# First-group attention prologue: new PSUM home for one output projection and reordered work on four engines

A Trainium2 kernel in raw Bass, reviewed for correctness before it was run.

## The reference

~~~python
import numpy as np
import jax
import jax.numpy as jnp
def _softmax(x, axis=-1):
    return jax.nn.softmax(x, axis=axis)
def _gelu(x):
    return jax.nn.gelu(x, approximate=True)
def _silu(x):
    return jax.nn.silu(x)
def _sigmoid(x):
    return jax.nn.sigmoid(x)
def _layernorm(x, axis=-1, eps=1e-05):
    m = jnp.mean(x, axis=axis, keepdims=True)
    v = jnp.var(x, axis=axis, keepdims=True)
    return (x - m) / jnp.sqrt(v + eps)
def _scatter_add(tgt, idx, src, axis=0):
    return tgt.at[idx].add(src)
def _segment_sum(src, seg, n):
    return jax.ops.segment_sum(src, seg, n)
kernel_name = 'mk_cond_seq_d1_seqx_r8_c1e380'
def setup_inputs(seed: int=0):
    np.random.seed(seed)
    _w = jnp.asarray
    def _rec_inputs():
        import jax
        import jax.numpy as jnp
        _rk = jax.random.key(seed)
        x = -0.0003929 + 0.9999 * jax.random.normal(jax.random.fold_in(_rk, 1), (32, 32, 256), jnp.float32)
        _lenS = 32 - jax.random.randint(jax.random.fold_in(_rk, 7), (32,), 0, max(1, 32 // 4) + 1, jnp.int32)
        _lenS2 = 32 - jax.random.randint(jax.random.fold_in(_rk, 8), (32,), 0, max(1, 32 // 4) + 1, jnp.int32)
        pos_BxS = jnp.broadcast_to(jnp.arange(32, dtype=jnp.int32), (32, 32))
        cond_2048 = 0.00782532 + 1.00527 * jax.random.normal(jax.random.fold_in(_rk, 12), (32, 256), jnp.float32)
        return (x, pos_BxS, cond_2048)
    x, pos_BxS, cond_2048 = _rec_inputs()
    def _L0_cond_setup():
        import jax, jax.numpy as jnp
        import numpy as np
        HIDDEN, NQ, NKV, HD, INTER = (256, 8, 1, 32, 1024)
        B, S = (4, 256)
        EPS = 1e-06
        ROPE_BASE = 10000.0
        def ada_rms(x, t, w, tw):
            n = x * jax.lax.rsqrt(jnp.mean(jnp.square(x), axis=-1, keepdims=True) + EPS)
            scale = t @ tw.T
            return n * (w * (1.0 + scale))[:, None, :]
        def apply_rope(x, pos_ids):
            half = HD // 2
            inv_freq = 1.0 / ROPE_BASE ** (jnp.arange(0, HD, 2, dtype=jnp.float32) / HD)
            ang = pos_ids.astype(jnp.float32)[:, :, None] * inv_freq
            cos = jnp.concatenate([jnp.cos(ang), jnp.cos(ang)], axis=-1)[:, None]
            sin = jnp.concatenate([jnp.sin(ang), jnp.sin(ang)], axis=-1)[:, None]
            x1, x2 = (x[..., :half], x[..., half:])
            rot = jnp.concatenate([-x2, x1], axis=-1)
            return x * cos + rot * sin
        key = jax.random.key(seed)
        ks = jax.random.split(key, 12)
        f32 = jnp.float32
        inp = {'x': jax.random.normal(ks[0], (B, S, HIDDEN), f32), 'pos_ids': jnp.broadcast_to(jnp.arange(S, dtype=jnp.int32), (B, S)), 'time_emb': jax.random.normal(ks[1], (B, HIDDEN), f32), 'ln1_w': jnp.ones((HIDDEN,), f32), 'ln1_tw': jax.random.normal(ks[2], (HIDDEN, HIDDEN), f32) * 0.02, 'ln2_w': jnp.ones((HIDDEN,), f32), 'ln2_tw': jax.random.normal(ks[3], (HIDDEN, HIDDEN), f32) * 0.02, 'Wq': jax.random.normal(ks[4], (NQ * HD, HIDDEN), f32) * 0.02, 'Wk': jax.random.normal(ks[5], (NKV * HD, HIDDEN), f32) * 0.02, 'Wv': jax.random.normal(ks[6], (NKV * HD, HIDDEN), f32) * 0.02, 'Wo': jax.random.normal(ks[7], (HIDDEN, NQ * HD), f32) * 0.02, 'Wg': jax.random.normal(ks[8], (INTER, HIDDEN), f32) * 0.02, 'Wu': jax.random.normal(ks[9], (INTER, HIDDEN), f32) * 0.02, 'Wd': jax.random.normal(ks[10], (HIDDEN, INTER), f32) * 0.02}
        return inp
    _L0_cond_all = _L0_cond_setup()
    _L0_cond_in = {k: v for k, v in _L0_cond_all.items() if k in ('ln1_w', 'ln1_tw', 'ln2_w', 'ln2_tw', 'Wq', 'Wk', 'Wv', 'Wo', 'Wg', 'Wu', 'Wd')}
    del _L0_cond_all
    return {'x': x, 'pos_BxS': pos_BxS, 'cond_2048': cond_2048, 'L0_cond_ln1_w': _L0_cond_in['ln1_w'], 'L0_cond_ln1_tw': _L0_cond_in['ln1_tw'], 'L0_cond_ln2_w': _L0_cond_in['ln2_w'], 'L0_cond_ln2_tw': _L0_cond_in['ln2_tw'], 'L0_cond_Wq': _L0_cond_in['Wq'], 'L0_cond_Wk': _L0_cond_in['Wk'], 'L0_cond_Wv': _L0_cond_in['Wv'], 'L0_cond_Wo': _L0_cond_in['Wo'], 'L0_cond_Wg': _L0_cond_in['Wg'], 'L0_cond_Wu': _L0_cond_in['Wu'], 'L0_cond_Wd': _L0_cond_in['Wd']}
def reference(x, pos_BxS, cond_2048, L0_cond_ln1_w, L0_cond_ln1_tw, L0_cond_ln2_w, L0_cond_ln2_tw, L0_cond_Wq, L0_cond_Wk, L0_cond_Wv, L0_cond_Wo, L0_cond_Wg, L0_cond_Wu, L0_cond_Wd):
    import jax
    import jax.numpy as jnp
    def _L0_cond_ref(x, pos_ids, time_emb, ln1_w, ln1_tw, ln2_w, ln2_tw, Wq, Wk, Wv, Wo, Wg, Wu, Wd):
        import jax, jax.numpy as jnp
        import numpy as np
        HIDDEN, NQ, NKV, HD, INTER = (256, 8, 1, 32, 1024)
        B, S = (4, 256)
        EPS = 1e-06
        ROPE_BASE = 10000.0
        def ada_rms(x, t, w, tw):
            n = x * jax.lax.rsqrt(jnp.mean(jnp.square(x), axis=-1, keepdims=True) + EPS)
            scale = t @ tw.T
            return n * (w * (1.0 + scale))[:, None, :]
        def apply_rope(x, pos_ids):
            half = HD // 2
            inv_freq = 1.0 / ROPE_BASE ** (jnp.arange(0, HD, 2, dtype=jnp.float32) / HD)
            ang = pos_ids.astype(jnp.float32)[:, :, None] * inv_freq
            cos = jnp.concatenate([jnp.cos(ang), jnp.cos(ang)], axis=-1)[:, None]
            sin = jnp.concatenate([jnp.sin(ang), jnp.sin(ang)], axis=-1)[:, None]
            x1, x2 = (x[..., :half], x[..., half:])
            rot = jnp.concatenate([-x2, x1], axis=-1)
            return x * cos + rot * sin
        b, s, _ = x.shape
        g = NQ // NKV
        res = x
        h = ada_rms(x, time_emb, ln1_w, ln1_tw)
        q = (h @ Wq.T).reshape(b, s, NQ, HD).transpose(0, 2, 1, 3)
        k = (h @ Wk.T).reshape(b, s, NKV, HD).transpose(0, 2, 1, 3)
        v = (h @ Wv.T).reshape(b, s, NKV, HD).transpose(0, 2, 1, 3)
        q = apply_rope(q, pos_ids)
        k = apply_rope(k, pos_ids)
        qg = q.reshape(b, NKV, g, s, HD)
        scores = jnp.einsum('bkgsd,bktd->bkgst', qg, k) / jnp.sqrt(jnp.float32(HD))
        attn = jax.nn.softmax(scores, axis=-1)
        ctx = jnp.einsum('bkgst,bktd->bkgsd', attn, v)
        ctx = ctx.reshape(b, NQ, s, HD).transpose(0, 2, 1, 3).reshape(b, s, NQ * HD)
        x = res + ctx @ Wo.T
        res = x
        h = ada_rms(x, time_emb, ln2_w, ln2_tw)
        mlp = jax.nn.silu(h @ Wg.T) * (h @ Wu.T) @ Wd.T
        return res + mlp
    x = _L0_cond_ref(x, pos_BxS, cond_2048, L0_cond_ln1_w, L0_cond_ln1_tw, L0_cond_ln2_w, L0_cond_ln2_tw, L0_cond_Wq, L0_cond_Wk, L0_cond_Wv, L0_cond_Wo, L0_cond_Wg, L0_cond_Wu, L0_cond_Wd)
    return x
_drawn_inputs = setup_inputs
def setup_inputs(seed=0):
    import zlib
    import numpy as np
    out = dict(_drawn_inputs(seed))
    spreads = {'L0_cond_ln1_w': (1.0, 0.6), 'L0_cond_ln2_w': (1.0, 0.6)}
    factors = {'cond_2048': 2.988,
     'L0_cond_ln1_tw': 8.0,
     'L0_cond_ln2_tw': 3.164,
     'L0_cond_Wq': 8.0,
     'L0_cond_Wk': 8.0,
     'L0_cond_Wv': 2.803,
     'L0_cond_Wo': 2.87}
    for name, (base, spread) in spreads.items():
        noise = np.random.default_rng([zlib.crc32(name.encode()), seed]).standard_normal(out[name].shape)
        drawn = base * np.exp(spread * noise) if base else spread * noise
        out[name] = jnp.asarray(drawn.astype(out[name].dtype))
    for name, factor in factors.items():
        out[name] = (out[name] * factor).astype(out[name].dtype)
    return out
~~~

## The kernel before

This version passed the check below.

Parts that the change does not touch are left out, as marked.

~~~python
from contextlib import ExitStack
import numpy as np
import concourse.bass as bass
from concourse import mybir
F32 = mybir.dt.float32
F32R = mybir.dt.float32r
I32 = mybir.dt.int32
ALU = mybir.AluOpType
ACT = mybir.ActivationFunctionType
AX = mybir.AxisListType
P = 128
BATCH, SEQ, HIDDEN = 32, 32, 256
HEADS, HD, INTER = 8, 32, 1024
TOKENS = BATCH * SEQ
HALF = HD // 2
KH = HIDDEN // P
QK = (HEADS + 1) * HD
QKV = QK + HD
BPT = P // SEQ
TILES = TOKENS // P
CT = 2
GROUPS = TILES // CT
GT = CT * P
GB = CT * BPT
HG = HEADS // BPT
CHUNKS = INTER // P
VB = BPT * HD
GU = 2 * KH * P
EPS = 1e-6
ROPE_BASE = 10000.0
RING = 3
A_COND, A_TW1 = 0, KH * BATCH
A_COLS = A_TW1 + KH * HIDDEN
S_LN1, S_LN2 = 0, KH
S_MASK = S_LN2 + KH
S_FREQ = S_MASK + BPT
S_COLS = S_FREQ + HALF
B_ID, B_TW2 = 0, P
B_WO = B_TW2 + KH * HIDDEN
B_COLS = B_WO + HG * HIDDEN
TURN = 2 * np.pi
TURN_1 = 6.28125
TURN_2 = float(np.float32(TURN - TURN_1))
ROUNDER = 1.5 * 2**23
PI_32 = 3.1415925
def block_program(nc, xT, x_tok, pos, pack_s, pack_a, w_qkv, pack_b, w_gu, w_d, out):
    with ExitStack() as ctx:
        def sb(name, shape, dt=F32):
            return ctx.enter_context(nc.sbuf_tensor(name, shape, dt))
        def sem(name):
            return ctx.enter_context(nc.semaphore(name))
        xt = sb("xt", [P, GROUPS, KH, GT])
        xk = sb("xk", [P, TILES, HIDDEN])
        pos_sb = sb("pos_sb", [P, TILES], I32)
        small = sb("small", [P, S_COLS])
# ... lines 56 to 58 left out
        wgu = sb("wgu", [P, CHUNKS, GU])
        wd = sb("wd", [P, CHUNKS, HIDDEN])
        cond = pa[:, A_COND:A_TW1].rearrange("p (k b) -> p k b", k=KH)
        tw1 = pa[:, A_TW1:A_COLS].rearrange("p (k n) -> p k n", k=KH)
# ... lines 63 to 68 left out
        wgu_h, wgu_l = sb("wgu_h", [P, CHUNKS, GU], F32R), sb("wgu_l", [P, CHUNKS, GU], F32R)
        wd_h, wd_l = sb("wd_h", [P, CHUNKS, HIDDEN], F32R), sb("wd_l", [P, CHUNKS, HIDDEN], F32R)
        ang = sb("ang", [P, TILES, HALF])
        turns = sb("turns", [P, TILES, HALF])
# ... lines 73 to 78 left out
        mod_wide = sb("mod_wide", [P, KH, GT])
        blank = sb("blank", [P, HIDDEN])
        one = sb("one", [P, 1])
        primed = sb("primed", [P, 2])
# ... lines 83 to 86 left out
        sqT = sb("sqT", [P, CT, KH, P])
        sq1, sq2 = sb("sq1", [P, CT, HIDDEN]), sb("sq2", [P, CT, HIDDEN])
        ms1, rstd1 = (sb(n, [P, TILES]) for n in ("ms1", "rstd1"))
        rot_a = sb("rot_a", [P, CT, QK])
# ... lines 91 to 102 left out
        ms2, rstd2 = (sb(n, [P, TILES]) for n in ("ms2", "rstd2"))
        xn = sb("xn", [P, CT, HIDDEN])
        h2_h = sb("h2_h", [P, KH, GT], F32R)
        h2_l = sb("h2_l", [P, KH, GT], F32R)
# ... lines 107 to 110 left out
        ps_a = ctx.enter_context(nc.psum_tensor("ps_a", [P, CT, 512], F32))
        ps_s = ctx.enter_context(nc.psum_tensor("ps_s", [P, 512], F32))
        ps_t = ctx.enter_context(nc.psum_tensor("ps_t", [P, 512], F32))
        ps_gu = ctx.enter_context(nc.psum_tensor("ps_gu", [P, RING, 2, GT], F32))
        ps_d = ctx.enter_context(nc.psum_tensor("ps_d", [P, CT, HIDDEN], F32))
# ... lines 116 to 132 left out
        sqT_ready, msT_ps, msT_ready = sem("sqT_ready"), sem("msT_ps"), sem("msT_ready")
        ms1_ready, rstd1_ready = sem("ms1_ready"), sem("rstd1_ready")
        qkv_ready = [sem(f"qkv_ready{g}") for g in range(GROUPS)]
        qkv_copied = sem("qkv_copied")
        rotb_ready, rot_ready = sem("rotb_ready"), sem("rot_ready")
        late_b, late_a, late_v, late_qk = sem("late_b"), sem("late_a"), sem("late_v"), sem("late_qk")
        qk_ready, qkT_ready, kbd_ready, vbd_ready = sem("qk_ready"), sem("qkT_ready"), sem("kbd_ready"), sem("vbd_ready")
        scores_ready, top_ready, below_ready = sem("scores_ready"), sem("top_ready"), sem("below_ready")
        prob_ready, probT_ps, probT_ready = sem("prob_ready"), sem("probT_ps"), sem("probT_ready")
        ctx_ready, inv_ready, ctxn_ready, ctxT_ready = sem("ctx_ready"), sem("inv_ready"), sem("ctxn_ready"), sem("ctxT_ready")
        proj_ready, x2_ready = sem("proj_ready"), sem("x2_ready")
        ms2_ready, rstd2_ready = sem("ms2_ready"), sem("rstd2_ready")
        mod_wide_ready, mod_tok = sem("mod_wide_ready"), sem("mod_tok")
# ... lines 146 to 159 left out
            sp.dma_start(xt[:, 2], xT[:, 2]).then_inc(in_xt[2], 16)
            sp.dma_start(xt[:, 3], xT[:, 3]).then_inc(in_xt[3], 16)
            sp.dma_start(wgu[:, 0:2, :], w_gu[:, 0:2]).then_inc(in_wgu[0], 16)
            sp.dma_start(xk[:, 0:CT, :], x_tok[:, 0:CT]).then_inc(in_xk[0], 16)
            sp.dma_start(xt[:, 1], xT[:, 1]).then_inc(in_xt[1], 16)
            sp.dma_start(wgu[:, 2:4, :], w_gu[:, 2:4]).then_inc(in_wgu[1], 16)
            sp.dma_start(xk[:, CT:2 * CT, :], x_tok[:, CT:2 * CT]).then_inc(in_xk[1], 16)
            for n in range(2, 4):
                sp.dma_start(wgu[:, 2 * n:2 * n + 2, :], w_gu[:, 2 * n:2 * n + 2]).then_inc(in_wgu[n], 16)
            sp.dma_start(xk[:, 2 * CT:TILES, :], x_tok[:, 2 * CT:TILES]).then_inc(in_xk[2], 16)
            for n in range(2):
                sp.dma_start(wd[:, 4 * n:4 * n + 4, :], w_d[:, 4 * n:4 * n + 4]).then_inc(in_wd[n], 16)
            for g in range(GROUPS - 1):
                sp.wait_ge(final_ready, CT * (g + 1))
                sp.dma_start(out_v[:, bass.ds(g * CT, CT), :], xk[:, bass.ds(g * CT, CT), :]).then_inc(out_done, 16)
            for c in range(CT):
                t = TILES - CT + c
                sp.wait_ge(final_ready, t + 1)
                sp.dma_start(out_v[:, t, :], xk[:, t, :]).then_inc(out_done, 16)
            sp.wait_ge(out_done, 16 * (GROUPS - 1 + CT))
        def done(g, c, n):
            return g * CT + c + n
        def span(c, n, width):
            return slice(c * width, (c + n) * width)
        def bank_gu(n):
            return ps_gu[:, n].rearrange("p u t -> p (u t)")
        def bank_s(g, c, n):
            return bank_gu(0) if (g, c) == (0, 1) else ps_s[:, :]
        def bank_t(g, c, n):
            return ps_t[:, :]
        def bank_p(g, c):
            return (ps_s, ps_t)[c][:, 0:HIDDEN] if g else ps_s[:, span(c, 1, HIDDEN)]
        def bank_x(g, c):
            return (ps_s, ps_t)[c][:, 0:HIDDEN] if g else ps_t[:, span(c, 1, HIDDEN)]
        def bank_qkv(g, c):
            return (ps_a[:, c, :] if g < 2 else bank_gu(1 + c))[:, 0:QKV]
        bank_mod = ((ps_s[:, 0:P], ps_t[:, 0:P]), (bank_gu(0)[:, 0:P], bank_gu(0)[:, P:2 * P]))
        def bank_ms(c):
            return (ps_d[:, 0, 0:P], bank_gu(1)[:, 0:P])[c]
        sums = (ps_d[:, 0, :], ps_a[:, 1, 0:HIDDEN])
        def per_batch(m, g, c, n):
            return m[:, :, bass.ds(g * GB + c * BPT, n * BPT)].unsqueeze(3).broadcast_to([P, KH, n * BPT, SEQ])
        def by_batch(ap, c, n):
            return ap[:, :, span(c, n, P)].rearrange("p k (b s) -> p k b s", s=SEQ)
        def modulate_tiles(engine, g, c, n):
            return engine.tensor_tensor(by_batch(hx[:, g], c, n), by_batch(xt[:, g], c, n), per_batch(mod[0], g, c, n),
                                        ALU.mult)
        def split_products(pe, ps, lhs_h, lhs_l, rhs_h, rhs_l, first, last):
            pe.matmul(ps, lhs_h, rhs_h, start=first, stop=False)
            pe.matmul(ps, lhs_h, rhs_l, start=False, stop=False)
            return pe.matmul(ps, lhs_l, rhs_h, start=False, stop=last)
        @block.tensor
        def _(pe):
            def norm_scale(n):
                w, loaded = ((tw1, in_pa), (tw2, in_pb))[n]
                pe.wait_ge(loaded, 16)
                for f in range(KH):
                    for k in range(KH):
                        mm = pe.matmul(bank_mod[n][f].rearrange("p (r b) -> p r b", b=BATCH), w[:, k, span(f, 1, P)],
                                       cond[:, k, :].unsqueeze(1).broadcast_to([P, P // BATCH, BATCH]),
                                       start=(k == 0), stop=(k == KH - 1))
                    mm.then_inc(mod_ps, 1)
            def warm(n, width=HIDDEN):
                for _ in range(n):
                    pe.matmul(ps_d[:, 0, 0:width], blank[:, 0:P], blank[:, 0:width], start=True, stop=True)
# ... lines 225 to 231 left out
            def mean_square(c):
# ... lines 233 to 236 left out
                mm.then_inc(msT_ps, 1)
            def qkv(g, c, k):
                if k == 0:
                    if g == 0:
# ... lines 241 to 253 left out
                if k == KH - 1:
                    mm.then_inc(qkv_ready[g], 1)
            def scores(g, c0, n):
                if g:
                    pe.wait_ge(x2_ready, CT * g)
                    pe.wait_ge(h2_lo, CT * g)
                elif c0:
                    pe.wait_ge(mod_wide_ready, 1)
                else:
                    pe.wait_ge(mod_ready[0], 1)
                pe.wait_ge(kbd_ready, done(g, c0, n))
                pe.wait_ge(qkT_ready, done(g, c0, n))
                for c in range(c0, c0 + n):
                    for j in range(HG):
                        mm = pe.matmul(bank_s(g, c0, n)[:, span(c * HG + j, 1, P)], qkT[:, c, span(j, 1, P)],
                                       kbd[:, c].rearrange("p b t -> p (b t)"), start=True, stop=True)
                mm.then_inc(scores_ready, n)
            def turn_probs(g, c, n):
                pe.wait_ge(prob_ready, done(g, c, n))
                if g:
                    pe.wait_ge(h2_lo, CT * g)
                elif c:
                    pe.wait_ge(probT_ready, c)
                else:
                    pe.wait_ge(mod_ready[0], 1)
                for i in range(c * HG, (c + n) * HG):
                    mm = pe.transpose(bank_t(g, c, n)[:, span(i, 1, P)], prob[:, span(i, 1, P)], ident)
                mm.then_inc(probT_ps, n)
            def context(g, c, n):
                pe.wait_ge(probT_ready, done(g, c, n))
                pe.wait_ge(vbd_ready, done(g, c, n))
                pe.wait_ge(ones_ready, 1)
                if g:
                    pe.wait_ge(ctxn_ready, CT * g)
                if g > 1:
                    pe.wait_ge(final_ready, CT * (g - 1))
                else:
                    pe.wait_ge(qk_ready, done(g, c, n))
                for i in range(c * HG, (c + n) * HG):
                    mm = pe.matmul(ctx_ps[:, i, 0:VB + BPT], probT[:, span(i, 1, P)], vbd[:, i // HG, :],
                                   start=True, stop=True)
                mm.then_inc(ctx_ready, n)
            def project(g, c0, n):
                pe.wait_ge(ctxT_ready, done(g, c0, n))
                pe.wait_ge(below_ready, done(g, c0, n))
                pe.wait_ge(probT_ready, done(g, c0, n))
                if g == 0 and c0:
                    pe.wait_ge(x2_ready, c0)
                for c in range(c0, c0 + n):
                    for j in range(HG):
                        mm = pe.matmul(bank_p(g, c), ctxT[:, c * HG + j, :], wo[:, j, :],
                                       start=(j == 0), stop=(j == HG - 1))
                    mm.then_inc(proj_ready, 1)
            def turn_x(g, c0, n):
                pe.wait_ge(xn_ready, done(g, c0, n))
                if g:
                    pe.wait_ge(x2_ready, done(g, c0, n))
                else:
                    pe.wait_ge(probT_ready, CT)
                    if c0:
                        pe.wait_ge(h2_lo, c0)
                for c in range(c0, c0 + n):
                    for k in range(KH):
                        mm = pe.transpose(bank_x(g, c)[:, span(k, 1, P)], xn[:, c, span(k, 1, P)], ident)
                    mm.then_inc(xnT_ps, 1)
            def gate_up(g, m, c=0, n=CT):
                pe.wait_ge(h2_hi, done(g, c, n))
                if g == 0:
                    pe.wait_ge(wgu_hi, m + 1)
                    pe.wait_ge(wgu_lo, m + 1)
                slot = g * CHUNKS + m
                if slot == 0:
                    pe.wait_ge(below_ready, CT)
                if slot in (1, 2):
                    pe.wait_ge(qkv_copied, CT + slot)
                if slot >= RING:
                    pe.wait_ge(hf_ready, slot - RING + 1)
                cols = span(c, n, P)
                for part in range(2):
                    for step, (w, h) in enumerate(((wgu_h, h2_h), (wgu_l, h2_h), (wgu_h, h2_l))):
                        if part == 0 and step == 2 and m == 0:
                            pe.wait_ge(h2_lo, done(g, c, n))
                        for k in range(KH):
                            mm = pe.matmul(ps_gu[:, slot % RING, part, cols], w[:, m, span(part * KH + k, 1, P)],
                                           h[:, k, cols], start=(step == 0 and k == 0),
                                           stop=(step == 2 and k == KH - 1))
                if c + n == CT:
                    mm.then_inc(gu_ready, 1)
            def down(g, c, m0, m1):
                if m0 == 0 and c == 0 and g:
                    pe.wait_ge(final_ready, CT * g)
                for m in range(m0, m1):
                    pe.wait_ge(wd_hi, m // 4 + 1)
                    pe.wait_ge(wd_lo, m // 2 + 1)
                    pe.wait_ge(hf_hi, g * CHUNKS + m + 1)
                    pe.wait_ge(hf_lo, g * CHUNKS + m + 1)
                    sl = slice(c * P, (c + 1) * P)
                    mm = split_products(pe, sums[c], hf_h[:, m, sl], hf_l[:, m, sl], wd_h[:, m, :], wd_l[:, m, :],
                                        m == 0, m == CHUNKS - 1)
                if m1 == CHUNKS:
                    mm.then_inc(down_ready, 1)
            pe.wait_ge(blank_ready, 1)
            warm(3)
            norm_scale(0)
            pe.wait_ge(blank_ready, 2)
            mean_square(0)
            qkv(0, 0, 0)
            mean_square(1)
            qkv(0, 0, 1)
            qkv(0, 1, 0)
            qkv(0, 1, 1)
            norm_scale(1)
            qkv(2, 0, 0)
            scores(0, 0, 1)
            qkv(2, 0, 1)
            qkv(2, 1, 0)
            scores(0, 1, 1)
            turn_mod()
            turn_probs(0, 0, 1)
            qkv(2, 1, 1)
            context(0, 0, 1)
            turn_probs(0, 1, 1)
            qkv(3, 0, 0)
            context(0, 1, 1)
            qkv(3, 0, 1)
            project(0, 0, 1)
            qkv(3, 1, 0)
            project(0, 1, 1)
            qkv(3, 1, 1)
            qkv(1, 0, 0)
            turn_x(0, 0, 1)
            qkv(1, 0, 1)
            qkv(1, 1, 0)
            qkv(1, 1, 1)
            turn_x(0, 1, 1)
            gate_up(0, 0)
            gate_up(0, 1)
            scores(1, 0, CT)
            gate_up(0, 2)
            gate_up(0, 3)
            turn_probs(1, 0, CT)
            gate_up(0, 4)
            context(1, 0, CT)
            gate_up(0, 5)
            gate_up(0, 6)
            project(1, 0, CT)
            gate_up(0, 7)
            down(0, 0, 0, 4)
            down(0, 1, 0, 3)
            turn_x(1, 0, CT)
            down(0, 0, 4, 7)
            down(0, 1, 3, 7)
            down(0, 0, 7, CHUNKS)
            down(0, 1, 7, CHUNKS)
            for g in range(1, GROUPS - 1):
                a = g + 1
                gate_up(g, 0)
                gate_up(g, 1)
                scores(a, 0, CT)
                for m in range(2, 5):
                    gate_up(g, m)
                turn_probs(a, 0, CT)
                gate_up(g, 5)
                context(a, 0, CT)
# ... lines 418 to 435 left out
        def _(dve):
# ... lines 437 to 481 left out
            def raw(g, c):
                return bank_qkv(g, c)
            def rotate_b(g, c):
                dve.wait_ge(qkv_ready[g], c + 1)
                if g:
                    dve.wait_ge(qk_ready, CT * (g - 1) + c + 1)
                else:
                    dve.wait_ge(sin_ready, 2)
                dve.wait_ge(rstd1_ready, done(g, c, 1))
# ... lines 491 to 525 left out
            def turn_qk(g, c, n):
                if g > 1:
                    dve.wait_ge(late_qk, g - 1)
                else:
                    dve.wait_ge(qk_ready, done(g, c, n))
                if g:
# ... lines 532 to 540 left out
            def turn_k(g, c):
                dve.wait_ge(qk_ready, done(g, c, 1))
                if g:
                    dve.wait_ge(scores_ready, done(g - 1, c, 1))
                else:
                    dve.wait_ge(kbd_zero, 1)
                for b in range(BPT):
# ... lines 548 to 550 left out
            def by_row(ap):
                return ap.rearrange("p (n t) -> p n t", t=SEQ)
            def take_max(g, c, n):
                dve.wait_ge(scores_ready, done(g, c, n))
                s = by_row(bank_s(g, c, n)[:, span(c, n, HG * P)])
                t = top[:, span(c, n, HG * BPT)]
                dve.tensor_reduce(t, s, AX.X, ALU.max).then_inc(top_ready, n)
            def take_below(g, c, n):
                rows = n * HG * BPT
                s = by_row(bank_s(g, c, n)[:, span(c, n, HG * P)])
# ... lines 561 to 564 left out
                dve.tensor_tensor(by_row(below[:, span(c, n, HG * P)]), s, t.unsqueeze(2).broadcast_to([P, rows, SEQ]),
                                  ALU.subtract).then_inc(below_ready, n)
            def invert(g, c, n):
                ns = span(c, n, HG)
                dve.wait_ge(ctx_ready, done(g, c, n))
                dve.reciprocal(inv[:, ns, :], ctx_ps[:, ns, VB:VB + BPT]).then_inc(inv_ready, n)
            def normalise(g, c, n):
                ns = span(c, n, HG)
                dve.wait_ge(inv_ready, done(g, c, n))
                dve.tensor_tensor(ctxn[:, span(c, n, HG * P)].rearrange("p (n b d) -> p n b d", b=BPT, d=HD),
                                  ctx_ps[:, ns, 0:VB].rearrange("p n (b d) -> p n b d", d=HD),
                                  inv[:, ns, :].unsqueeze(3).broadcast_to([P, n * HG, BPT, HD]),
                                  ALU.mult).then_inc(ctxn_ready, n)
            def turn_ctx(g, c, n):
                dve.wait_ge(ctxn_ready, done(g, c, n))
                if g:
# ... lines 581 to 583 left out
            def add_attention(g, c):
                dve.wait_ge(proj_ready, done(g, c, 1))
                if g:
                    dve.wait_ge(ms1_ready, CT * g)
                else:
                    dve.wait_ge(in_xk[0], 16)
                x = xk[:, g * CT + c, :]
                dve.tensor_tensor(x, bank_p(g, c), x, ALU.add).then_inc(x2_ready, 1)
            def squares_2(c):
                dve.wait_ge(x2_ready, c + 1)
                dve.tensor_tensor_reduce(out=sq2[:, c, :], in0=xk[:, c, :], in1=xk[:, c, :], scale=1.0 / HIDDEN,
                                         scalar=EPS, op0=ALU.mult, op1=ALU.add,
                                         accum_out=ms2[:, c:c + 1]).then_inc(ms2_ready, 1)
            def normed_x2(c):
                dve.wait_ge(rstd2_ready, c + 1)
                dve.wait_ge(mod_tok, 1)
# ... lines 600 to 615 left out
                n = g * CHUNKS + m
                dve.wait_ge(th_ready, n + 1)
                if n >= RING:
                    dve.wait_ge(hf_ready, n - RING + 1)
                dve.scalar_tensor_tensor(out=sg[:, n % RING], in0=th[:, n % RING], scalar=1.0,
                                         in1=ps_gu[:, n % RING, 0, :], op0=ALU.add, op1=ALU.mult).then_inc(sg_ready, 1)
            def hidden(g, m):
                n = g * CHUNKS + m
                dve.wait_ge(sg_ready, n + 1)
                if g:
                    dve.wait_ge(hf_lo, n - CHUNKS + 1)
                dve.tensor_tensor(hf[:, m], sg[:, n % RING], ps_gu[:, n % RING, 1, :], ALU.mult).then_inc(hf_ready, 1)
            def finish(g, c):
                t = g * CT + c
                dve.wait_ge(down_ready, t + 1)
                dve.scalar_tensor_tensor(out=xk[:, t, :], in0=sums[c], scalar=0.5, in1=xk[:, t, :],
                                         op0=ALU.mult, op1=ALU.add).then_inc(final_ready, 1)
            angles()
            dve.tensor_copy(vbd[:, :, VB:VB + BPT], mask.unsqueeze(1).broadcast_to([P, CT, BPT])).then_inc(ones_ready, 1)
            rotate_b(0, 0)
            rotate_a(0, 0)
            add_rotation(0, 0)
            turn_qk(0, 0, 1)
            spread_k(0, 0)
            rotate_b(0, 1)
            rotate_a(0, 1)
            add_rotation(0, 1)
            turn_qk(0, 1, 1)
            spread_k(0, 1)
            take_max(0, 0, 1)
            take_below(0, 0, 1)
            spread_v(0, 0)
            spread_v(0, 1)
            take_max(0, 1, 1)
            take_below(0, 1, 1)
            invert(0, 0, 1)
            normalise(0, 0, 1)
            turn_ctx(0, 0, 1)
            invert(0, 1, 1)
            normalise(0, 1, 1)
            add_attention(0, 0)
            turn_ctx(0, 1, 1)
            squares_2(0)
            normed_x2(0)
            add_attention(0, 1)
            squares_2(1)
            rotate_b(1, 0)
            low_x2(0, 0)
            normed_x2(1)
            rotate_a(1, 0)
            add_rotation(1, 0)
            turn_qk(1, 0, 1)
            turn_k(1, 0)
            spread_v(1, 0)
            rotate_b(1, 1)
            low_x2(0, 1)
            rotate_a(1, 1)
            add_rotation(1, 1)
            turn_qk(1, 1, 1)
            turn_k(1, 1)
            gated(0, 0)
            hidden(0, 0)
            spread_v(1, 1)
            for g in range(GROUPS - 1):
                a, b = g + 1, g + 2
                if g:
                    gated(g, 0)
                    hidden(g, 0)
                gated(g, 1)
                hidden(g, 1)
                take_max(a, 0, CT)
                take_below(a, 0, CT)
                gated(g, 2)
                hidden(g, 2)
                if g:
                    for c in range(CT):
                        finish(g - 1, c)
                gated(g, 3)
                hidden(g, 3)
                gated(g, 4)
# ... lines 696 to 700 left out
                normalise(a, 0, CT)
                turn_ctx(a, 0, CT)
                if g == 0:
                    gated(g, 5)
# ... lines 705 to 712 left out
                gated(g, 7)
                hidden(g, 7)
                for c in range(CT):
                    modulate_x2(a, c)
                for c in range(CT):
                    low_x2(a, c)
                if b < GROUPS:
                    turn_qk(b, 0, CT)
            g = GROUPS - 1
            for m in range(CHUNKS):
                gated(g, m)
                hidden(g, m)
                if m == 0:
                    for c in range(CT):
                        finish(g - 1, c)
            for c in range(CT):
                finish(g, c)
        @block.scalar
        def _(act):
            act.dma_start(small[:, :], pack_s).then_inc(in_small, 16)
            def squares_T(c):
                act.wait_ge(in_xt[0], 16)
                act.activation(sqT[:, c], xt[:, 0, :, span(c, 1, P)], ACT.Square,
                               scale=float(HIDDEN) ** -0.5).then_inc(sqT_ready, 1)
            def weigh_x(k):
                act.wait_ge(in_xt[0], 16)
                act.wait_ge(in_small, 16)
                act.activation(xl[:, k, :], xt[:, 0, k, :], ACT.Copy, scale=ln[0][:, k:k + 1]).then_inc(xl_ready, 1)
            def squares_1(g, c):
                t = g * CT + c
                act.wait_ge(in_xk[min(g, 2)], 16)
                act.activation(sq1[:, c, :], xk[:, t, :], ACT.Square, scale=float(HIDDEN) ** -0.5,
                               accum_out=ms1[:, t:t + 1]).then_inc(ms1_ready, 1)
            def squares_2(g, c):
                t = g * CT + c
                act.wait_ge(x2_ready, t + 1)
                act.activation(sq2[:, c, :], xk[:, t, :], ACT.Square, scale=float(HIDDEN) ** -0.5,
                               accum_out=ms2[:, t:t + 1]).then_inc(ms2_ready, 1)
            def modulation():
                act.wait_ge(mod_ps, 2 * KH)
                act.wait_ge(in_small, 16)
                for f in range(KH):
                    ins = act.activation(mod[1][:, f, :], bank_mod[1][f][:, 0:BATCH], ACT.Identity,
                                         bias=ln[1][:, f:f + 1], scale=ln[1][:, f:f + 1])
                ins.then_inc(mod_ready[1], 1)
                for f in range(KH):
                    ins = act.activation(mod_wide[:, f, :].rearrange("p (b s) -> p b s", s=SEQ),
                                         bank_mod[1][f][:, 0:GB].unsqueeze(2).broadcast_to([P, GB, SEQ]), ACT.Identity,
                                         bias=ln[1][:, f:f + 1], scale=ln[1][:, f:f + 1])
                ins.then_inc(mod_wide_ready, 1)
            def copy_qkv(g, c):
                act.wait_ge(qkv_ready[g], c + 1)
                act.activation(qkv_sb[:, g * CT + c, :], bank_qkv(g, c), ACT.Copy).then_inc(qkv_copied, 1)
            def scale_x(g, c):
                t = g * CT + c
                act.wait_ge(rstd2_ready, t + 1)
                act.wait_ge(xnT_ps, CT * g)
                act.activation(xn[:, c, :], xk[:, t, :], ACT.Copy, scale=rstd2[:, t:t + 1]).then_inc(xn_ready, 1)
            def high_x2(g, c):
                if g:
                    act.wait_ge(h2_ready, done(g - 1, c, 1))
                    act.wait_ge(gu_ready, CHUNKS * g)
                else:
                    act.wait_ge(xnT_ps, c + 1)
                act.activation(h2_h[:, :, span(c, 1, P)], bank_x(g, c).rearrange("p (k n) -> p k n", k=KH),
                               ACT.Copy).then_inc(h2_hi, 1)
            def exps(g, c, n):
                act.wait_ge(below_ready, done(g, c, n))
                if g:
                    act.wait_ge(probT_ps, CT * g)
                sl = span(c, n, HG * P)
                act.activation(prob[:, sl], below[:, sl], ACT.Exp, scale=float(HD) ** -0.5).then_inc(prob_ready, n)
            def copy_probT(g, c, n):
                act.wait_ge(probT_ps, done(g, c, n))
                if g:
# ... lines 788 to 793 left out
                if n >= RING:
                    act.wait_ge(sg_ready, n - RING + 1)
                act.activation(th[:, n % RING], ps_gu[:, n % RING, 0, :], ACT.Tanh, scale=0.5).then_inc(th_ready, 1)
            def high_hidden(g, m):
                n = g * CHUNKS + m
                act.wait_ge(hf_ready, n + 1)
                if g:
                    act.wait_ge(down_ready, CT * g)
                act.activation(hf_h[:, m], hf[:, m], ACT.Copy).then_inc(hf_hi, 1)
            def high_gu(m):
                act.wait_ge(in_wgu[m // 2], 16)
                act.activation(wgu_h[:, m, :], wgu[:, m, :], ACT.Copy).then_inc(wgu_hi, 1)
            def high_down(n):
                act.wait_ge(in_wd[n], 16)
                act.activation(wd_h[:, 4 * n:4 * n + 4, :], wd[:, 4 * n:4 * n + 4, :], ACT.Copy).then_inc(wd_hi, 1)
            act.wait_ge(blank_ready, 1)
            act.activation(primed[:, 0:1], blank[:, 0:1], ACT.Sin)
            weigh_x(0)
            squares_T(0)
            weigh_x(1)
            squares_T(1)
            act.wait_ge(chain, 6)
            for half, sign in enumerate((-1.0, 1.0)):
                act.activation(sin[:, half], sin_in[:, :, :], ACT.Sin, scale=sign).then_inc(sin_ready, 1)
            act.wait_ge(chain, 8)
            act.activation(cos[:, :, :, :], cos_in[:, :, :].unsqueeze(2).broadcast_to([P, TILES, 2, HALF]),
                           ACT.Sin).then_inc(sin_ready, 1)
            act.activation(primed[:, 1:2], blank[:, 0:1], ACT.Exp)
            high_gu(0)
            modulation()
            high_gu(1)
            exps(0, 0, 1)
            copy_qkv(2, 0)
            copy_probT(0, 0, 1)
            copy_qkv(2, 1)
            squares_1(1, 0)
            squares_1(1, 1)
            high_gu(2)
            exps(0, 1, 1)
            copy_probT(0, 1, 1)
            high_gu(3)
            copy_qkv(3, 0)
            high_gu(4)
            squares_1(2, 0)
            squares_1(2, 1)
            high_x2(0, 0)
            high_gu(5)
            copy_qkv(3, 1)
            high_gu(6)
            high_x2(0, 1)
            high_gu(7)
            high_down(0)
            for g in range(GROUPS - 1):
                a, b = g + 1, g + 2
                tanh(g, 0)
                tanh(g, 1)
                high_hidden(g, 0)
                high_hidden(g, 1)
                tanh(g, 2)
                exps(a, 0, CT)
                tanh(g, 3)
                high_hidden(g, 2)
                if g == 0:
                    copy_probT(a, 0, CT)
                elif b < GROUPS:
                    for c in range(CT):
                        squares_1(b, c)
                tanh(g, 4)
                if g:
                    copy_probT(a, 0, CT)
                high_hidden(g, 3)
                if g == 0:
# ... lines 866 to 886 left out
        def _(pool):
            roots = [0]
            def first_root_1(c):
                pool.wait_ge(msT_ready, c + 1)
                pool.tensor_tensor(rstd1[:, c:c + 1], ms1[:, c:c + 1], half_neg[:, 0:1],
                                   ALU.pow).then_inc(rstd1_ready, 1)
            def first_root_2(c):
                pool.wait_ge(ms2_ready, c + 1)
                pool.tensor_tensor(rstd2[:, c:c + 1], ms2[:, c:c + 1], half_neg[:, 0:1],
# ... lines 896 to 901 left out
            def root_1(g):
                pool.wait_ge(ms1_ready, CT * g)
                root(ms1, rstd1, rstd1_ready, CT * g)
            def root_2(g):
# ... lines 906 to 911 left out
            def modulate_x(g):
                pool.wait_ge(in_xt[g], 16)
                modulate_tiles(pool, g, 0, CT).then_inc(hx_ready[g], 1)
            def low_gu(m):
                pool.wait_ge(wgu_hi, m + 1)
                pool.tensor_tensor(wgu_l[:, m, :], wgu[:, m, :], wgu_h[:, m, :].bitcast(F32),
# ... lines 918 to 923 left out
            def tiles(g):
                return slice(g * CT, (g + 1) * CT)
            def late_tables(g):
                ts = tiles(g)
# ... lines 928 to 957 left out
                pool.wait_ge(qkT_ready, CT * g)
                pool.wait_ge(kbd_ready, CT * g)
                pool.tensor_tensor(qk_rot[:, :, :], rot_a[:, :, :], rot_b[:, :, :], ALU.add).then_inc(late_qk, 1)
            def spread_k(g):
                pool.wait_ge(qkT_ready, CT * (g + 1))
                pool.wait_ge(scores_ready, CT * g)
                pool.tensor_tensor(kbd[:, :, :, :],
                                   qkT[:, :, HEADS * HD:QK].unsqueeze(2).broadcast_to([P, CT, BPT, SEQ]),
                                   mask.unsqueeze(1).unsqueeze(3).broadcast_to([P, CT, BPT, SEQ]),
                                   ALU.mult).then_inc(kbd_ready, CT)
            def spread_v(g):
                pool.wait_ge(late_v, g - 1)
                pool.wait_ge(ctx_ready, CT * g)
                for c in range(CT):
                    v = qkv_sb[:, g * CT + c, QK:QKV].unsqueeze(1).broadcast_to([P, BPT, HD])
                    pool.tensor_tensor(vbd[:, c, 0:VB].rearrange("p (b d) -> p b d", b=BPT), v,
                                       mask.unsqueeze(2).broadcast_to([P, BPT, HD]), ALU.mult).then_inc(vbd_ready, 1)
            pool.memset(half_neg[:, :], -0.5).then_inc(eps_ready, 1)
            pool.memset(eps[:, :], EPS).then_inc(eps_ready, 1)
            pool.memset(kbd[:, 1, :, :], 0.0).then_inc(kbd_zero, 1)
            pool.wait_ge(eps_ready, 2)
            first_root_1(0)
            first_root_1(1)
            pool.wait_ge(mod_ready[0], 1)
            modulate_x(2)
            pool.wait_ge(kbd_ready, 1)
            modulate_x(3)
            pool.wait_ge(kbd_ready, 2)
            modulate_x(1)
            low_gu(0)
            low_gu(1)
            root_1(1)
            first_root_2(0)
            low_gu(2)
            low_gu(3)
            first_root_2(1)
            low_gu(4)
            low_gu(5)
            low_gu(6)
            low_gu(7)
            low_hidden(0, 0)
            root_1(2)
            late_tables(2)
            low_hidden(0, 1)
            low_down(0)
            low_hidden(0, 2)
            low_down(1)
            low_hidden(0, 3)
            late_rotate_b(2, 0)
            low_hidden(0, 4)
            low_down(2)
            low_hidden(0, 5)
            low_down(3)
            low_hidden(0, 6)
            root_2(1)
            low_hidden(0, 7)
            late_rotate_b(2, 1)
            late_rotate_a(2)
            late_add(2)
            spread_k(2)
            for g in range(1, GROUPS - 1):
                a, b = g + 1, g + 2
                low_hidden(g, 0)
                spread_v(a)
                low_hidden(g, 1)
                low_hidden(g, 2)
                if b < GROUPS:
# ... lines 1025 to 1043 left out
def kernel(**inputs):
# ... lines 1045 to 1047 left out
    def rows(w, parts):
        return w.reshape(parts, P, -1).transpose(1, 0, 2)
    x2d = a["x"].reshape(TOKENS, HIDDEN)
    xT = x2d.T.reshape(KH, P, GROUPS, GT).transpose(1, 2, 0, 3)
    x_tok = rows(x2d, TILES)
# ... lines 1053 to 1066 left out
    for name, v in (("xT", xT), ("x_tok", x_tok), ("pos", pos), ("pack_s", pack_s), ("pack_a", pack_a), ("w_qkv", w_qkv),
# ... lines 1068 to 1070 left out
        args.append(nc.dram_tensor("in_" + name, v.shape, mybir.dt.from_np(v.dtype), kind="ExternalInput").ap())
    args.append(nc.dram_tensor("out_x", (TOKENS, HIDDEN), F32, kind="ExternalOutput").ap())
    block_program(nc, *args)
    r = run(nc, [arrays], core_ids=[0])
    return r.results[0]["out_x"].reshape(BATCH, SEQ, HIDDEN)
~~~

## The change

The change lets the two tiles of the first token group run through attention with less waiting on each other. Tile 1's output projection moves from the second half of `ps_s` to the front of `bank_gu(0)`, so it no longer waits for tile 0's residual add to leave the bank. The prologue queues of PE, DVE, ACT and Pool are reordered so that both tiles' max/subtract, exp and probability transposes run early and the normalisation root `first_root_2(1)` comes sooner. The waits of `project`, `gate_up` and `squares_1` are adjusted to the new order.

~~~diff
--- before.py
+++ after.py
@@ -187,9 +187,9 @@
             return bank_gu(0) if (g, c) == (0, 1) else ps_s[:, :]
         def bank_t(g, c, n):
             return ps_t[:, :]
         def bank_p(g, c):
-            return (ps_s, ps_t)[c][:, 0:HIDDEN] if g else ps_s[:, span(c, 1, HIDDEN)]
+            return (ps_s, ps_t)[c][:, 0:HIDDEN] if g else (ps_s, bank_gu(0))[c][:, 0:HIDDEN]
         def bank_x(g, c):
             return (ps_s, ps_t)[c][:, 0:HIDDEN] if g else ps_t[:, span(c, 1, HIDDEN)]
         def bank_qkv(g, c):
             return (ps_a[:, c, :] if g < 2 else bank_gu(1 + c))[:, 0:QKV]
@@ -297,9 +297,9 @@
                 pe.wait_ge(ctxT_ready, done(g, c0, n))
                 pe.wait_ge(below_ready, done(g, c0, n))
                 pe.wait_ge(probT_ready, done(g, c0, n))
                 if g == 0 and c0:
-                    pe.wait_ge(x2_ready, c0)
+                    pe.wait_ge(below_ready, CT)
                 for c in range(c0, c0 + n):
                     for j in range(HG):
                         mm = pe.matmul(bank_p(g, c), ctxT[:, c * HG + j, :], wo[:, j, :],
                                        start=(j == 0), stop=(j == HG - 1))
@@ -322,9 +322,9 @@
                     pe.wait_ge(wgu_hi, m + 1)
                     pe.wait_ge(wgu_lo, m + 1)
                 slot = g * CHUNKS + m
                 if slot == 0:
-                    pe.wait_ge(below_ready, CT)
+                    pe.wait_ge(x2_ready, CT)
                 if slot in (1, 2):
                     pe.wait_ge(qkv_copied, CT + slot)
                 if slot >= RING:
                     pe.wait_ge(hf_ready, slot - RING + 1)
@@ -370,20 +370,20 @@
             scores(0, 1, 1)
             turn_mod()
             turn_probs(0, 0, 1)
             qkv(2, 1, 1)
+            turn_probs(0, 1, 1)
             context(0, 0, 1)
-            turn_probs(0, 1, 1)
             qkv(3, 0, 0)
             context(0, 1, 1)
             qkv(3, 0, 1)
             project(0, 0, 1)
             qkv(3, 1, 0)
             project(0, 1, 1)
             qkv(3, 1, 1)
             qkv(1, 0, 0)
+            qkv(1, 0, 1)
             turn_x(0, 0, 1)
-            qkv(1, 0, 1)
             qkv(1, 1, 0)
             qkv(1, 1, 1)
             turn_x(0, 1, 1)
             gate_up(0, 0)
@@ -643,26 +643,26 @@
             turn_qk(0, 1, 1)
             spread_k(0, 1)
             take_max(0, 0, 1)
             take_below(0, 0, 1)
+            take_max(0, 1, 1)
+            take_below(0, 1, 1)
             spread_v(0, 0)
             spread_v(0, 1)
-            take_max(0, 1, 1)
-            take_below(0, 1, 1)
             invert(0, 0, 1)
             normalise(0, 0, 1)
             turn_ctx(0, 0, 1)
             invert(0, 1, 1)
             normalise(0, 1, 1)
+            turn_ctx(0, 1, 1)
             add_attention(0, 0)
-            turn_ctx(0, 1, 1)
             squares_2(0)
-            normed_x2(0)
             add_attention(0, 1)
             squares_2(1)
+            normed_x2(0)
             rotate_b(1, 0)
+            normed_x2(1)
             low_x2(0, 0)
-            normed_x2(1)
             rotate_a(1, 0)
             add_rotation(1, 0)
             turn_qk(1, 0, 1)
             turn_k(1, 0)
@@ -740,8 +740,10 @@
                 act.activation(xl[:, k, :], xt[:, 0, k, :], ACT.Copy, scale=ln[0][:, k:k + 1]).then_inc(xl_ready, 1)
             def squares_1(g, c):
                 t = g * CT + c
                 act.wait_ge(in_xk[min(g, 2)], 16)
+                if g > 1:
+                    act.wait_ge(ms1_ready, done(g - 2, c, 1))
                 act.activation(sq1[:, c, :], xk[:, t, :], ACT.Square, scale=float(HIDDEN) ** -0.5,
                                accum_out=ms1[:, t:t + 1]).then_inc(ms1_ready, 1)
             def squares_2(g, c):
                 t = g * CT + c
@@ -821,17 +823,17 @@
             act.activation(primed[:, 1:2], blank[:, 0:1], ACT.Exp)
             high_gu(0)
             modulation()
             high_gu(1)
+            copy_qkv(2, 0)
+            high_gu(2)
             exps(0, 0, 1)
-            copy_qkv(2, 0)
+            exps(0, 1, 1)
             copy_probT(0, 0, 1)
             copy_qkv(2, 1)
+            copy_probT(0, 1, 1)
             squares_1(1, 0)
             squares_1(1, 1)
-            high_gu(2)
-            exps(0, 1, 1)
-            copy_probT(0, 1, 1)
             high_gu(3)
             copy_qkv(3, 0)
             high_gu(4)
             squares_1(2, 0)
@@ -985,13 +987,13 @@
             pool.wait_ge(kbd_ready, 2)
             modulate_x(1)
             low_gu(0)
             low_gu(1)
+            low_gu(2)
             root_1(1)
             first_root_2(0)
-            low_gu(2)
+            first_root_2(1)
             low_gu(3)
-            first_root_2(1)
             low_gu(4)
             low_gu(5)
             low_gu(6)
             low_gu(7)
~~~

## The check

The check is the build for the chip, then a run in the instruction-level simulator with its race detector on. The run must end, and the outputs must be finite and agree with the reference within bounds. The ways it can end:

A. it passes
B. a data race: two accesses to the same memory (SBUF, PSUM or DRAM) that nothing orders, a PSUM bank conflict among them
C. a semaphore race: a wait that different increments can meet, or an increment or clear that is not ordered with a wait and can change what the wait sees
D. deadlock or hang: instructions wait on each other for ever, whether the build finds the cycle, the simulator stops, or the run times out
E. NaN or inf turns up in an output or on the way
F. wrong values: finite, but they differ from the reference by more than the check allows
G. a read of memory that was never written or still holds another tile's data, or an access out of bounds
H. the build refuses the kernel: no space, an operand or instruction that the hardware rules do not allow, or a check of the builder such as low-precision accumulation
I. the chip stops the program with an error

## The review, before the run

The code is raw Bass, so the orders between engines must be written into the kernel; here they come from a semaphore or a chain of them.

**`bank_gu(0)`, the moved projection.** The bank's users, in order:
- `norm_scale(1)` writes columns 0:256 and ACT `modulation` reads them. `scores(0,1)` waits `mod_wide_ready` 1 before writing 256:512.
- DVE `take_max(0,1)` and `take_below(0,1)` read 256:512.
- `project(0,1)` writes 0:256. It waits `below_ready` 2, both through `done(0,1,1)` and the new line, and PE already holds `mod_wide_ready`.
- `add_attention(0,1)` reads it after `proj_ready` 2 and raises `x2_ready` to 2.
- `gate_up(0,0)` writes the bank next and now waits `x2_ready` at `CT`=2.

Every neighbour is ordered at bank level. No accumulation group is open in this bank when `start=True` clears its bits. The interleaved `qkv(3,1,·)` group lives in `bank_gu(2)`.

**`ps_s`.** `project(0,0)` waits `below_ready` 1. `add_attention(0,0)` reads while `project(0,1)` writes another bank, so dropping `x2_ready` there is sound. `scores(1,…)` waits `x2_ready` 2.

**Side effect of the dropped wait.** The old `x2_ready` 1 also told PE that `normalise(0,1)` had left `ps_a`. `project(0,1)` still waits `ctxT_ready` 2. `turn_ctx(0,1)` itself waits `ctxn_ready` 2, so `qkv(1,·)` cannot overwrite live context sums.

**`ps_t`.** `turn_probs(0,1)` waits `probT_ready` 1. `turn_x(0,0)` waits `probT_ready` 2. `turn_x(0,1)` waits `h2_lo` 1, after both the ACT and the DVE read of tile 0.

**`ps_a`.** `context(0,c)` waits `vbd_ready` and `qk_ready` at c+1. `spread_v(0,1)` reads the other bank while `context(0,0)` writes.

**Same-engine reuse on ACT.** `squares_1(1,·)` now follows `copy_probT(0,1)`, so the old round trip through PE no longer separates it from `squares_1(2,·)`, which rewrites `sq1`. The new wait covers this:
- g=2 needs `ms1_ready` 1 and 2, raised by the g=1 calls.
- g=3 needs 3 and 4, raised by the g=2 calls.

ACT is the only visible producer of that semaphore.

**Other reuse.**
- `prob`, `below`, `top`, `ctxn`, `xn` and `sq2` are split by tile inside group 0.
- Rewrites of `prob` wait `probT_ps` 2, and `scale_x` waits `xnT_ps` 2.
- `normed_x2(0)` reads `xk` after DVE has waited `x2_ready` 2.

**Deadlock trace.**
- PE's `scores(0,1)` waits for `turn_qk`, `spread_k` and `modulation`, none of them behind `take_below(0,1)`. DVE can therefore finish `take_below(0,1)` before `spread_v`.
- ACT then runs `exps(0,0)` and `exps(0,1)`. PE does `turn_probs(0,0)`, ACT `copy_probT(0,0)`, PE `qkv(2,1,1)` and `turn_probs(0,1)`, and then `context(0,0)`.
- `copy_qkv(2,0)` needs `qkv(2,0,1)`, which precedes `scores(0,1)`.
- DVE `turn_ctx(0,1)` needs only `context(0,1)`, issued before `project(0,0)`.
- `rotate_b(1,0)` needs `qkv(1,0,1)`, now before `turn_x(0,0)`, and `rstd1_ready` 3 from `root_1(1)`.
- Pool's `low_gu(2)` needs `wgu_hi` 3, which needs ACT `high_gu(2)`, whose own wait is only for a DMA. `first_root_2(1)` needs `squares_2(1)`, which now precedes `normed_x2(0)`.

No cycle appears.

**Counts and shapes.** `wgu_hi` and `wgu_lo` still rise in order of m, and `qkv_copied` rises in the order (2,0), (2,1), (3,0), (3,1). `bank_gu(0)[:, 0:HIDDEN]` is 256 fp32 inside one 2 KiB bank. `add_attention` has one PSUM input. The arithmetic is unchanged.

**Least trust.** The omitted bodies of `qkv`, `turn_mod` and `normed_x2`. `turn_mod` most likely fills `ps_d`, because 512 columns fit nowhere else free at that point. If the modulation sat in `bank_gu(0)`, the new projection would overwrite it. A transitive same-engine order lost like the `sq1` one is the other candidate, and none was found.

Chances: A 88, B 6, C 1, D 2, E 0.5, F 1.5, G 0.5, H 0.5, I 0.
Forecast: A

## The result

The version passed the check.

## An earlier try

An earlier version of this change failed with a data race:

~~~text
RaceCondition: Single-core race (core 0)
WRITE(sq1) without proper synchronization with prior op WRITE(sq1) which is Activation instruction #23, but this WRITE is only synchronized with Activation instructions through #22.
Prior Instruction I-1706 : ACT Activation wait:S[in_xk1]>=16 out=[dt.float32@sq1_set:[[512, 128], [1, 256]], dt.float32@ms1_set+2:[[8, 128], [1, 1]]] in=[dt.float32@xk_set+512:[[2048, 128], [1, 256]], 0, 0.0625, 0] func=ActivationFunctionType.Square  update:S[ms1_ready]++1
Current Instruction I-1718 : ACT Activation wait:S[in_xk2]>=16 out=[dt.float32@sq1_set:[[512, 128], [1, 256]], dt.float32@ms1_set+4:[[8, 128], [1, 1]]] in=[dt.float32@xk_set+1024:[[2048, 128], [1, 256]], 0, 0.0625, 0] func=ActivationFunctionType.Square  update:S[ms1_ready]++1
~~~

From that version to this one:

~~~diff
--- before.py
+++ after.py
@@ -365,30 +365,30 @@
             norm_scale(1)
             qkv(2, 0, 0)
             scores(0, 0, 1)
             qkv(2, 0, 1)
             qkv(2, 1, 0)
             scores(0, 1, 1)
             turn_mod()
             turn_probs(0, 0, 1)
             qkv(2, 1, 1)
+            turn_probs(0, 1, 1)
             context(0, 0, 1)
-            turn_probs(0, 1, 1)
             qkv(3, 0, 0)
             context(0, 1, 1)
             qkv(3, 0, 1)
             project(0, 0, 1)
             qkv(3, 1, 0)
             project(0, 1, 1)
             qkv(3, 1, 1)
             qkv(1, 0, 0)
+            qkv(1, 0, 1)
             turn_x(0, 0, 1)
-            qkv(1, 0, 1)
             qkv(1, 1, 0)
             qkv(1, 1, 1)
             turn_x(0, 1, 1)
             gate_up(0, 0)
             gate_up(0, 1)
             scores(1, 0, CT)
             gate_up(0, 2)
             gate_up(0, 3)
             turn_probs(1, 0, CT)
@@ -650,24 +650,24 @@
             spread_v(0, 1)
             invert(0, 0, 1)
             normalise(0, 0, 1)
             turn_ctx(0, 0, 1)
             invert(0, 1, 1)
             normalise(0, 1, 1)
             turn_ctx(0, 1, 1)
             add_attention(0, 0)
             squares_2(0)
-            normed_x2(0)
             add_attention(0, 1)
             squares_2(1)
+            normed_x2(0)
             rotate_b(1, 0)
+            normed_x2(1)
             low_x2(0, 0)
-            normed_x2(1)
             rotate_a(1, 0)
             add_rotation(1, 0)
             turn_qk(1, 0, 1)
             turn_k(1, 0)
             spread_v(1, 0)
             rotate_b(1, 1)
             low_x2(0, 1)
             rotate_a(1, 1)
             add_rotation(1, 1)
@@ -735,18 +735,20 @@
                 act.activation(sqT[:, c], xt[:, 0, :, span(c, 1, P)], ACT.Square,
                                scale=float(HIDDEN) ** -0.5).then_inc(sqT_ready, 1)
             def weigh_x(k):
                 act.wait_ge(in_xt[0], 16)
                 act.wait_ge(in_small, 16)
                 act.activation(xl[:, k, :], xt[:, 0, k, :], ACT.Copy, scale=ln[0][:, k:k + 1]).then_inc(xl_ready, 1)
             def squares_1(g, c):
                 t = g * CT + c
                 act.wait_ge(in_xk[min(g, 2)], 16)
+                if g > 1:
+                    act.wait_ge(ms1_ready, done(g - 2, c, 1))
                 act.activation(sq1[:, c, :], xk[:, t, :], ACT.Square, scale=float(HIDDEN) ** -0.5,
                                accum_out=ms1[:, t:t + 1]).then_inc(ms1_ready, 1)
             def squares_2(g, c):
                 t = g * CT + c
                 act.wait_ge(x2_ready, t + 1)
                 act.activation(sq2[:, c, :], xk[:, t, :], ACT.Square, scale=float(HIDDEN) ** -0.5,
                                accum_out=ms2[:, t:t + 1]).then_inc(ms2_ready, 1)
             def modulation():
                 act.wait_ge(mod_ps, 2 * KH)
@@ -817,26 +819,26 @@
                 act.activation(sin[:, half], sin_in[:, :, :], ACT.Sin, scale=sign).then_inc(sin_ready, 1)
             act.wait_ge(chain, 8)
             act.activation(cos[:, :, :, :], cos_in[:, :, :].unsqueeze(2).broadcast_to([P, TILES, 2, HALF]),
                            ACT.Sin).then_inc(sin_ready, 1)
             act.activation(primed[:, 1:2], blank[:, 0:1], ACT.Exp)
             high_gu(0)
             modulation()
             high_gu(1)
             copy_qkv(2, 0)
+            high_gu(2)
             exps(0, 0, 1)
+            exps(0, 1, 1)
             copy_probT(0, 0, 1)
-            exps(0, 1, 1)
             copy_qkv(2, 1)
             copy_probT(0, 1, 1)
             squares_1(1, 0)
             squares_1(1, 1)
-            high_gu(2)
             high_gu(3)
             copy_qkv(3, 0)
             high_gu(4)
             squares_1(2, 0)
             squares_1(2, 1)
             high_x2(0, 0)
             high_gu(5)
             copy_qkv(3, 1)
             high_gu(6)
@@ -980,23 +982,23 @@
             first_root_1(1)
             pool.wait_ge(mod_ready[0], 1)
             modulate_x(2)
             pool.wait_ge(kbd_ready, 1)
             modulate_x(3)
             pool.wait_ge(kbd_ready, 2)
             modulate_x(1)
             low_gu(0)
             low_gu(1)
+            low_gu(2)
             root_1(1)
-            low_gu(2)
             first_root_2(0)
+            first_root_2(1)
             low_gu(3)
-            first_root_2(1)
             low_gu(4)
             low_gu(5)
             low_gu(6)
             low_gu(7)
             low_hidden(0, 0)
             root_1(2)
             late_tables(2)
             low_hidden(0, 1)
             low_down(0)
~~~

## Which parts matter

Each of these was run through the same check:

- the change without its part at lines 191 to 191 (from `return (ps_s, ps_t)[c][:, 0:HIDDEN] if g else ps_s[:, span(c, 1, HIDDE`) of the kernel before: failed with a data race ("PsumBankConflict: PSUM bank conflict (core 0): DVE READ(ps_s) and the earlier PE WRITE(ps_s) both use PSUM bank 2, partitions 0-31, and nothing orders them: the earlier instruction is PE instruction #46 and engine DVE is only synchronized with PE instructions through #43. Two engines may not access one 2048-byte PSUM bank within the same 32-partition quadrant at the same time, reads included and whether or not their bytes overlap (here partitions 0-127 on PE and 0-127 on DVE): the bank is one single-ported RAM per partition and the hardware does not arbi")
- the change without its part at lines 301 to 326 (from `pe.wait_ge(x2_ready, c0)`) of the kernel before: passed the check
- the change without its part at lines 656 to 744 (from `add_attention(0, 0)`) of the kernel before: failed with a data race ("RaceCondition: Single-core race (core 0) / WRITE(sq1) without proper synchronization with prior op WRITE(sq1) which is Activation instruction #24, but this WRITE is only synchronized with Activation instructions through #23. / Prior Instruction I-1708 : ACT Activation wait:S[in_xk1]>=16 out=[dt.float32@sq1_set:[[512, 128], [1, 256]], dt.float32@ms1_set+2:[[8, 128], [1, 1]]] in=[dt.float32@xk_set+512:[[2048, 128], [1, 256]], 0, 0.0625, 0] func=ActivationFunctionType.Square  update:S[ms1_ready]++1")

## Why

Three places carried the risk. The ablation runs and the earlier try bear on two of them; the third rests on reading the code.

**Tile 1's projection.** `project(0,1)` used to write columns 256:512 of `ps_s`, while `add_attention(0,0)` reads columns 0:256 of the same bank. The old line `pe.wait_ge(x2_ready, c0)` kept the two apart, as did `ctxT_ready` 2 while `turn_ctx(0,1)` stood behind `add_attention(0,0)` in DVE's queue. The change removes that wait, moves `turn_ctx(0,1)` ahead and sends tile 1 to `(ps_s, bank_gu(0))[c][:, 0:HIDDEN]`.

The run that kept the old `bank_p` beside the new waits and queue order failed: "DVE READ(ps_s) and the earlier PE WRITE(ps_s) both use PSUM bank 2 ... and nothing orders them". Disjoint columns did not help, because the rule is per bank and quadrant. The move is what makes the dropped wait legal.

In `bank_gu(0)` each neighbour is ordered:
- ACT's reads in `modulation` end before `mod_wide_ready` 1, which PE awaits in `scores(0,1)`.
- DVE's reads of the scores end before `below_ready` 2. `project(0,1)` awaits that through `done(0,1,1)` = 0+1+1 = 2.
- `add_attention(0,1)` reads after `proj_ready` 2 and raises `x2_ready` to 2.
- `gate_up(0,0)` writes after that.

**The two edited waits on PE.** The run with both old waits back passed. In `project`, the new `pe.wait_ge(below_ready, CT)` repeats a wait of 2 already made three lines above it.

In `gate_up`, `h2_hi` 2 already implies `x2_ready` 2. `high_x2(0,1)` needs `xnT_ps` 2, which needs `turn_x(0,1)` and `xn_ready` 2. That needs `rstd2_ready` 2, then `ms2_ready` 2, and `squares_2(1)` awaits `x2_ready` 2. So the new waits state an order that already held. Of these edits, the removal of `x2_ready` 1 is the one that loosens an order, and it does so because `turn_ctx(0,1)` now stands before `add_attention(0,0)` on DVE.

**`sq1`.** Before the change, ACT ran `squares_1(1,·)` ahead of `copy_probT(0,1)`. PE's `context(0,1)` awaited `probT_ready` 2, then issued `qkv(3,0,1)`, and ACT's `copy_qkv(3,0)` awaited that. This round trip proved the first writes of `sq1` finished before `squares_1(2,·)`.

The new order puts `squares_1(1,0)` directly behind `copy_probT(0,1)`, so the round trip stops one instruction short. The earlier try reported exactly that: prior #23, "only synchronized with Activation instructions through #22". Its operands fix the calls: `ms1_set+2` and `xk_set+512` at 256 columns a tile are tile 2, `squares_1(1,0)`. `ms1_set+4` is tile 4, `squares_1(2,0)`.

The run without lines 656 to 744 failed the same way with #24 and #23. One number higher fits `high_gu(2)` now standing earlier in ACT's queue.

The added `act.wait_ge(ms1_ready, done(g - 2, c, 1))` closes it. At g=2 it asks for 1 and 2, raised by the g=1 calls. At g=3 it asks for 3 and 4, raised by the g=2 calls.

**The new queue order.** PE now has `turn_probs(0,1)` before `context(0,0)`, so `prob_ready` 2 must not depend on `context(0,0)`. DVE runs `take_below(0,1)` before `invert(0,0)`, and ACT runs both `exps` before `copy_probT(0,0)`. Had `invert(0,0)` stood before `take_below(0,1)`, DVE would await `ctx_ready` 1 from a `context(0,0)` queued behind PE's wait on `prob_ready` 2: a cycle (not run).

**Not settled.** Lines 656 to 744 hold part of the DVE reorder and the `sq1` wait together, and no run removes the wait alone. From the printed code the wait is the part that matters, since between the two `squares_1` pairs ACT otherwise awaits only DMAs and PE's `qkv(3,0,1)`, and PE awaits none of the DVE calls moved in these lines before that. The PE, Pool and other ACT moves were not tested apart, and no timing is shown.

## On a chip

No chip run is shown. The Trainium skill's page "ScalarE: Activation LUTs" measures `exp` up to 165 ULP off on trn2. Whether the new order is faster is shown by nothing above.

## The review in hindsight

The forecast was right, and the deciding step was the search for orders that held only through another engine. The review wrote that "the old round trip through PE no longer separates it from `squares_1(2,·)`, which rewrites `sq1`" and then counted the new `ms1_ready` wait at g=2 and g=3. That is the fault the earlier try reported and the line that closes it.

The second sound step was to treat the dropped `x2_ready` wait and the new bank as one change: "reads while `project(0,1)` writes another bank, so dropping `x2_ready` there is sound". The run without the bank move confirms it.

One thing left unsaid: for `gate_up(0,0)` the review rested the order on "now waits `x2_ready` at `CT`=2". The run with the old waits back passed, because `h2_hi` 2 already carries `x2_ready` 2 through `squares_2(1)`. That step was right; the review did not say that this new wait adds no order. It did notice that the new wait in `project` repeats an existing one.

## What to carry to other kernels

When instructions are reordered on ACT, DVE or Pool, list the pairs on that engine that touch the same scratch buffer, at least one of them writing, and find the semaphore path or explicit drain that orders each pair. A path through another engine covers the signalling compute instruction and the compute that stands before it in its queue, so moving a write behind that instruction loses that path's order even though the two writes keep their program order. When a PSUM wait between two engines is dropped, check at bank and quadrant level: their accesses to disjoint columns of one bank still conflict within a quadrant, so check whether the two accesses still share a bank and quadrant, which other wait carries the order if they do, and who else uses the new bank if the buffer moves.
